# A change to a kernel

A Trainium2 kernel in Tile for eight cores. Each change is traced through the code before it is run; then its result is given, and at the end why.

## The inputs

From the reference program:

~~~python
kernel_name = 'mk_adaln_d1_jaxref_r4_555c22'
~~~

The reference program's inputs, by name, type and shape, before any split over the cores:

~~~text
L0_attn_x: bfloat16 [4, 512, 512]
L0_attn_Wq: bfloat16 [512, 2048]
L0_attn_bq: bfloat16 [2048]
L0_attn_Wk: bfloat16 [512, 2048]
L0_attn_bk: bfloat16 [2048]
L0_attn_Wv: bfloat16 [512, 2048]
L0_attn_bv: bfloat16 [2048]
L0_attn_Wo: bfloat16 [2048, 512]
L0_attn_bo: bfloat16 [512]
L0_ffn_gate_weight: bfloat16 [8, 512]
L0_ffn_w_gate: bfloat16 [8, 352, 512]
L0_ffn_w_up: bfloat16 [8, 352, 512]
L0_ffn_w_down: bfloat16 [8, 512, 352]
L0_ffn_sw_gate: bfloat16 [704, 512]
L0_ffn_sw_up: bfloat16 [704, 512]
L0_ffn_sw_down: bfloat16 [512, 704]
L0_c: bfloat16 [4, 512]
L0_wmod: bfloat16 [512, 3072]
~~~

## The kernel

This version passes the check below.

~~~python
from contextlib import ExitStack
import concourse.bass as bass
from concourse import mybir
from concourse.libnrt import PhysicalAddress, get_dma_mask_from_physical, logical_to_physical_core_id
BF = mybir.dt.bfloat16
F32 = mybir.dt.float32
I32 = mybir.dt.int32
ACT = mybir.ActivationFunctionType
ALU = mybir.AluOpType
AX = mybir.AxisListType
PSUM = bass.MemoryType.PSUM
ALL = [list(range(8))]
MESH = ("core_a", "core_b", "hbm")
P = 128
def phys_of(arm, rank):
    lg = arm.logical - arm.logical % 8 + rank
    return logical_to_physical_core_id(lg, arm.node_id_4, trn_type="TRN2")
def route(arm, rank):
    phys = phys_of(arm, rank)
    pa = PhysicalAddress.from_phys(phys, node_id=arm.node_id_4)
    return dict(pid=pa.pnc, routing_id=pa.rid, dma_engine_mask=get_dma_mask_from_physical(arm.pa.phys, phys))
def engines(arm, src, dst):
    return bin(get_dma_mask_from_physical(phys_of(arm, src), phys_of(arm, dst))).count("1")
def input_shard_spec():
    return {
        "L0_attn_x": (("core_a", "core_b"), None, None),
        "L0_c": (("core_a", "core_b"), None),
        "L0_attn_Wq": (None, "hbm"),
        "L0_attn_bq": ("hbm",),
        "L0_attn_Wk": (None, "hbm"),
        "L0_attn_bk": ("hbm",),
        "L0_attn_Wv": (None, "hbm"),
        "L0_attn_bv": ("hbm",),
        "L0_ffn_w_gate": (MESH, None, None),
        "L0_ffn_w_up": (MESH, None, None),
        "L0_ffn_w_down": (MESH, None, None),
        "L0_ffn_sw_gate": (MESH, None),
        "L0_ffn_sw_up": (MESH, None),
        "L0_ffn_sw_down": (None, MESH),
    }
def kernel(tc, ins, outs):
    nc = tc.nc
    out = outs[0]
    x_d = ins["L0_attn_x"]
    wq_d, wk_d, wv_d, wo_d = (ins["L0_attn_" + k] for k in ("Wq", "Wk", "Wv", "Wo"))
    bq_d, bk_d, bv_d, bo_d = (ins["L0_attn_" + k] for k in ("bq", "bk", "bv", "bo"))
    gw_d = ins["L0_ffn_gate_weight"]
    wmod_d, c_d = ins["L0_wmod"], ins["L0_c"]
    pid_s = nc.sync.partition_id()
    pid_v = nc.vector.partition_id()
    pid_g = nc.gpsimd.partition_id()
    SC = 1.0 / (128.0 ** 0.5)
    with ExitStack() as top:
        top.enter_context(tc.manual_schedule())
        pool = lambda name, bufs=1, **k: top.enter_context(tc.tile_pool(name=name, bufs=bufs, **k))
        per = pool("per")
        dram = pool("drm", space=bass.MemoryType.DRAM)
        w8 = pool("w8")
        xpool = pool("x2p")
        bab = pool("bab")
        px_ = pool("pexp", bufs=3)
        sp = pool("small", bufs=8)
        dp = pool("diag", bufs=2)
        pA = pool("pA", bufs=3, space=PSUM)
        pT = pool("pT", bufs=2, space=PSUM)
        pO = pool("pO", bufs=2, space=PSUM)
        pY = pool("pY", bufs=1, space=PSUM)
        gu = [[per.tile([P, 8, 2, 440], BF, name="gu%d%d" % (a, z)) for z in range(2)] for a in range(2)]
        wd = per.tile([P, 8, 3, 512], BF, name="wd")
        wdr = dram.tile([8, 56, 512], BF, name="wdr")
        recd = dram.tile([4, 512, 512], BF, name="recd")
        wdc = per.tile([112, 4, 512], BF, name="wdc")
        ident = per.tile([P, P], BF, name="ident")
        maskb = per.tile([P, 512], BF, name="maskb")
        gab = per.tile([P, 512], F32, name="gab")
        gbb = per.tile([P, 512], F32, name="gbb")
        modc = per.tile([P, 16], F32, name="modc")
        gwT = per.tile([P, 4, 8], BF, name="gwT")
        sc2 = per.tile([P, 4, 2], BF, name="sc2")
        mh = per.tile([P, 1], F32, name="mh")
        mh2 = per.tile([P, 2], F32, name="mh2")
        kT = per.tile([P, 8, 512], BF, name="kT")
        vv = per.tile([P, 4, 1024], BF, name="vv")
        kTp = per.tile([P, 8, 512], BF, name="kTp")
        vvp = per.tile([P, 4, 1024], BF, name="vvp")
        qT = per.tile([P, 16, 32, 8], BF, name="qT")
        oT = per.tile([P, 16, 256], BF, name="oT")
        xp = per.tile([P, 2, 512], BF, name="xp")
        bor = per.tile([1, 512], BF, name="bor")
        one1 = per.tile([1, P], BF, name="one1")
        cxs = ExitStack()
        class Unit:
            def __init__(self, pr, u):
                self.pr, self.u = pr, u
                self.kk, self.vv = (kT, vv) if pr < 4 else (kTp, vvp)
                self.ib = 1 if u else 0
                self.heads = (2 * pr, 2 * pr + 1) if u == 0 else (2 * pr + u - 1,)
                self.nz = len(self.heads)
                self.w = 512 if u else 256
            def logits(self, heat):
                w = self.w
                self.s = s = pA.tile([P, 512], F32, name="s", tag="a")
                for _ in range(heat):
                    nc.tensor.matmul(s[:], lhsT=ident[:], rhs=maskb[:], start=True, stop=True)
                for z, h in enumerate(self.heads):
                    nc.tensor.matmul(s[:, z * w:(z + 1) * w], lhsT=qT[:, h, self.ib * 16:(self.ib + 1) * 16, :].rearrange("p a b -> p (a b)"),
                                     rhs=self.kk[:, h % 8, 0:w], start=True, stop=True)
            def rowmax(self):
                self.nm = sp.tile([P, 2], F32, name="nm", tag="nm")
                w = self.w
                for z in range(self.nz):
                    x = self.s[:, z * w:(z + 1) * w]
                    nc.vector.tensor_tensor_reduce(out=x, in0=x, in1=maskb[:, 512 - w:512], scale=-1.0, scalar=3e38, op0=ALU.add, op1=ALU.min,
                                                   accum_out=self.nm[:, z:z + 1])
            def exps(self):
                self.sm = sp.tile([P, 2], F32, name="sm", tag="sm")
                self.p = px_.tile([P, 512], BF, name="p", tag="p")
                w = self.w
                for z in range(self.nz):
                    nc.scalar.activation(self.p[:, z * w:(z + 1) * w], self.s[:, z * w:(z + 1) * w], ACT.Exp, scale=-1.0, bias=self.nm[:, z:z + 1], accum_out=self.sm[:, z:z + 1])
            def recip(self):
                self.rs = sp.tile([P, 2], F32, name="rs", tag="rs")
                nc.vector.reciprocal(self.rs[:, 0:self.nz], self.sm[:, 0:self.nz])
            def diag(self):
                self.dg = dp.tile([P, 2, P], BF, name="dg", tag="dg")
                for z in range(self.nz):
                    nc.vector.tensor_scalar(out=self.dg[:, z, :], in0=ident[:], scalar1=self.rs[:, z:z + 1], scalar2=None, op0=ALU.mult)
            def turn(self):
                self.t = pT.tile([P, 4, P], F32, name="t", tag="t")
                for q in range(4):
                    nc.tensor.matmul(self.t[:, q, :], lhsT=self.p[:, q * P:(q + 1) * P], rhs=self.dg[:, q * P // self.w, :], start=True, stop=True)
            def turned(self, k):
                self.ts = px_.tile([P, 4, P], BF, name="ts", tag="ts")
                if k % 2 == 0 or k > 13 and k % 3:
                    nc.scalar.copy(self.ts[:], self.t[:])
                else:
                    nc.vector.tensor_copy(self.ts[:], self.t[:])
            def values(self):
                nsb = self.w // P
                if self.u < 2:
                    Unit.o = pO.tile([P, 2, P], F32, name="o", tag="o")
                for z, h in enumerate(self.heads):
                    for sb in range(nsb):
                        nc.tensor.matmul(Unit.o[:, h % 2, :], lhsT=self.vv[:, sb, (h % 8) * P:(h % 8 + 1) * P], rhs=self.ts[:, z * nsb + sb, :],
                                         start=(sb == 0), stop=(sb == nsb - 1))
            def valued(self):
                if self.u != 1:
                    nc.scalar.copy(oT[:, 2 * self.pr:2 * self.pr + 2, self.ib * P:(self.ib + 1) * P], Unit.o[:])
        with ExitStack() as ph1:
            ppool = lambda name, bufs=1, **k: ph1.enter_context(tc.tile_pool(name=name, bufs=bufs, **k))
            b4 = ppool("b4")
            e = ppool("early")
            cT = e.tile([P, 4], BF, name="cT")
            with nc.allow_non_contiguous_dma(reason="small"):
                nc.scalar.dma_start(out=cT[:], in_=c_d[0].rearrange("(n p) -> p n", p=P))
                bkc = e.tile([P, 8], BF, name="bkc")
                bqc = e.tile([P, 8], BF, name="bqc")
            xs = bab.tile([P, 4, 512], BF, name="xs", tag="bA")
            xv = x_d[0].rearrange("(n p) d -> p n d", p=P)
            for z in range(2):
                nc.sync.dma_start(out=xs[:, 2 * z:2 * z + 2, :], in_=xv[:, 2 * z:2 * z + 2, :])
            wmv = wmod_d.rearrange("(n p) f -> p n f", p=P)
            def load_wm(g, tag):
                w = (bab if tag == "bB" else b4).tile([P, 4, 512], BF, name="wm%d" % g, tag=tag)
                nc.sync.dma_start(out=w[:], in_=wmv[:, :, g * 512:(g + 1) * 512])
                return w
            wm0 = load_wm(0, "bB")
            wm1 = load_wm(1, "bC")
            with nc.allow_non_contiguous_dma(reason="small"):
                nc.sync.dma_start(out=bkc[:], in_=bk_d.rearrange("(n p) -> p n", p=P))
            wk = w8.tile([P, 4, 1024], BF, name="wk", tag="wA")
            wv = w8.tile([P, 4, 1024], BF, name="wv", tag="wB")
            wq = w8.tile([P, 4, 1024], BF, name="wq", tag="wC")
            nc.sync.dma_start(out=wk[:], in_=wk_d.rearrange("(n p) f -> p n f", p=P))
            nc.sync.dma_start(out=wv[:], in_=wv_d.rearrange("(n p) f -> p n f", p=P))
            nc.gpsimd.memset(ident[:], 0.0)
            nc.gpsimd.affine_select(out=ident[:], in_=ident[:], compare_op=ALU.not_equal, fill=1.0, base=0,
                                    pattern=[[-1, P]], channel_multiplier=1)
            nc.gpsimd.memset(mh[:], -0.5)
            nc.gpsimd.memset(maskb[:, 0:256], 0.0)
            nc.gpsimd.memset(mh2[:, 0:1], -0.25)
            nc.gpsimd.memset(mh2[:, 1:2], -0.5)
            nc.gpsimd.memset(one1[:], 1.0)
            it = e.tile([P, 1], I32, name="it")
            it2 = e.tile([P, 1], I32, name="it2")
            nc.gpsimd.iota(it[:], pattern=[[0, 1]], base=0, channel_multiplier=1)
            si = e.tile([P, 256], BF, name="si")
            nc.gpsimd.iota(si[:], pattern=[[1, 256]], base=0, channel_multiplier=0, allow_small_or_imprecise_dtypes=True)
            zero = qT[:, 0:2].rearrange("p a b c -> p (a b c)")
            nc.vector.memset(zero, 0.0)
            heat = pY.tile([P, 512], F32, name="heat", tag="y")
            def warm(n):
                for _ in range(n):
                    nc.tensor.matmul(heat[:], lhsT=zero[:, 0:P], rhs=zero, start=True, stop=True)
            warm(10)
            cf = e.tile([P, 4], F32, name="cf")
            ce = e.tile([P, 4], F32, name="ce")
            stats = e.tile([P, 4, 6], F32, name="stats")
            mv = e.tile([P, 4, 2], F32, name="mv")
            rstd = e.tile([P, 4], F32, name="rstd")
            xn = b4.tile([P, 4, 512], BF, name="xn", tag="bD")
            hT = e.tile([P, 4, 512], BF, name="hT")
            def mod_cols(w, slot, plus1):
                ps = pO.tile([P, 4], F32, name="pmc", tag="o")
                for m in range(4):
                    for k in range(4):
                        for q in range(2):
                            nc.tensor.matmul(ps[:, m:m + 1], lhsT=w[:, k, m * P:(m + 1) * P], rhs=sc2[:, k, q:q + 1],
                                             start=(k == 0 and q == 0), stop=(k == 3 and q == 1))
                def evac():
                    nc.vector.tensor_scalar(out=modc[:, slot * 4:slot * 4 + 4], in0=ps[:], scalar1=0.5, scalar2=plus1, op0=ALU.mult, op1=ALU.add)
                return evac
            def mod_rows(w, dst, half, sg, ps):
                for k in range(4):
                    for q in range(2):
                        nc.tensor.matmul(ps[:], lhsT=sc2[:, k, q:q + 1].to_broadcast([P, P]), rhs=w[:, k, :], start=(k == 0 and q == 0), stop=(k == 3 and q == 1))
                    if k == 1:
                        yield
                nc.vector.tensor_scalar(out=sg, in0=ps[:], scalar1=0.0, scalar2=0.5, op0=ALU.is_ge, op1=ALU.subtract)
                nc.scalar.activation(dst[:], ps[:], ACT.Abs, scale=half)
                yield
                nc.scalar.activation(dst[:], dst[:], ACT.Relu, bias=mh2[:, int(half == 1.0):int(half == 1.0) + 1])
                yield
                nc.vector.scalar_tensor_tensor(out=dst[:], in0=dst[:], scalar=0.5 * half, in1=sg, op0=ALU.add, op1=ALU.mult)
                yield
            if True:
                nc.scalar.activation(ce[:], cT[:], ACT.Tanh, scale=0.5)
                silu = [lambda: nc.vector.scalar_tensor_tensor(out=cf[:], in0=ce[:], scalar=1.0, in1=cT[:], op0=ALU.add, op1=ALU.mult),
                        lambda: nc.vector.tensor_copy(sc2[:, :, 0], cf[:]),
                        lambda: nc.vector.tensor_sub(sc2[:, :, 1], cf[:], sc2[:, :, 0])]
                for z in range(2):
                    for n in (2 * z, 2 * z + 1):
                        nc.vector.bn_stats(out=stats[:, n, :], in_=xs[:, n, :])
                        if n < 3:
                            silu[n]()
                    for n in (2 * z, 2 * z + 1):
                        nc.vector.bn_aggr(out=mv[:, n, :], in_=stats[:, n, :])
                    zz = slice(2 * z, 2 * z + 2)
                    nc.vector.tensor_scalar(out=rstd[:, zz], in0=mv[:, zz, 1], scalar1=1e-5, scalar2=None, op0=ALU.add)
                    nc.gpsimd.tensor_tensor(out=rstd[:, zz], in0=rstd[:, zz], in1=mh[:].to_broadcast([P, 2]), op=ALU.pow)
                warm(6)
                ev = [mod_cols(wm0, 0, 0.0)]
                warm(2)
                ev.append(mod_cols(wm1, 1, 1.0))
                for n in range(4):
                    nc.vector.tensor_scalar(out=xn[:, n, :], in0=xs[:, n, :], scalar1=mv[:, n, 0:1], scalar2=rstd[:, n:n + 1],
                                            op0=ALU.subtract, op1=ALU.mult)
                    if n > 1:
                        ev[n - 2]()
                for hc in range(4):
                    tp = (pT if hc < 2 else pA).tile([P, 512], BF, name="tp", tag="t" if hc < 2 else "a")
                    for n in range(4):
                        nc.tensor.transpose(tp[:, n * P:(n + 1) * P], xn[:, n, hc * P:(hc + 1) * P], ident[:])
                    if hc % 2:
                        nc.vector.tensor_scalar(out=hT[:, hc, :], in0=tp[:], scalar1=modc[:, 4 + hc:5 + hc], scalar2=modc[:, hc:hc + 1],
                                                op0=ALU.mult, op1=ALU.add)
                    else:
                        nc.scalar.activation(hT[:, hc, :], tp[:], ACT.Identity, bias=modc[:, hc:hc + 1], scale=modc[:, 4 + hc:5 + hc])
                nc.vector.tensor_scalar(out=it2[:], in0=it[:], scalar1=3, scalar2=3, op0=ALU.arith_shift_right, op1=ALU.logical_shift_left)
                tf = e.tile([P, 2], F32, name="tf")
                nc.vector.tensor_tensor(out=it2[:], in0=it2[:], in1=it[:], op=ALU.add)
                nc.vector.tensor_copy(tf[:, 0:1], it2[:])
                nc.vector.tensor_scalar(out=tf[:, 1:2], in0=tf[:, 0:1], scalar1=8.0, scalar2=None, op0=ALU.add)
                tj = e.tile([P, 1], F32, name="tj")
                nc.vector.tensor_copy(tj[:], tf[:, bass.ds(pid_v % 2, 1)])
                nc.vector.tensor_scalar(out=maskb[:, 256:512], in0=si[:], scalar1=tj[:], scalar2=-1e30, op0=ALU.is_gt, op1=ALU.mult)
                with nc.allow_non_contiguous_dma(reason="small"):
                    nc.gpsimd.dma_start(out=bqc[:], in_=bq_d.rearrange("(n p) -> p n", p=P))
                bvb = e.tile([P, 1024], BF, name="bvb")
                nc.gpsimd.dma_start(out=bvb[:], in_=bv_d.rearrange("(o f) -> o f", o=1).to_broadcast([P, 1024]))
                bkf = e.tile([P, 8], F32, name="bkf")
                bqf = e.tile([P, 8], F32, name="bqf")
                bqs = e.tile([P, 8], F32, name="bqs")
                nc.vector.tensor_copy(bkf[:], bkc[:])
                nc.vector.tensor_copy(bqf[:], bqc[:])
                nc.vector.tensor_scalar(out=bqs[:], in0=bqc[:], scalar1=SC, scalar2=None, op0=ALU.mult)
            hTr = e.tile([P, 2, 4, 256], BF, name="hTr")
            jg = pid_g % 2
            nc.gpsimd.tensor_copy(hTr[:, 0], hT[:, :, bass.ds(jg * 256, 256)])
            nc.gpsimd.tensor_copy(hTr[:, 1], hT[:, :, bass.ds(256 - jg * 256, 256)])
            raws = []
            for a in range(2):
                wr, ws = ins["L0_ffn_" + ("w_gate", "w_up")[a]], ins["L0_ffn_" + ("sw_gate", "sw_up")[a]]
                raw = bab.tile([P, 4, 512], BF, name="raw%d" % a, tag="b" + "AB"[a])
                raws.append(raw)
                nc.sync.dma_start(out=raw[:, 0:2, :], in_=wr[0, 0:256].rearrange("(n p) h -> p n h", p=P))
                nc.sync.dma_start(out=raw[0:96, 2, :], in_=wr[0, 256:352])
                nc.sync.dma_start(out=raw[96:128, 2, :], in_=ws[0:32])
                nc.sync.dma_start(out=raw[0:56, 3, :], in_=ws[32:88])
            rawd = b4.tile([P, 4, 512], BF, name="rawd", tag="bC")
            nc.sync.dma_start(out=rawd[:, :, 0:352], in_=ins["L0_ffn_w_down"][0].rearrange("(n p) f -> p n f", p=P))
            nc.sync.dma_start(out=rawd[:, :, 352:440], in_=ins["L0_ffn_sw_down"].rearrange("(n p) f -> p n f", p=P))
            nc.sync.dma_start(out=wq[:], in_=wq_d.rearrange("(n p) f -> p n f", p=P))
            gwr = e.tile([8, 512], BF, name="gwr")
            nc.gpsimd.dma_start(out=gwr[:], in_=gw_d[:, :])
            nc.gpsimd.dma_start(out=bor[:], in_=bo_d.rearrange("(o f) -> o f", o=1))
            xr = x_d[0].rearrange("(i r z) d -> i r z d", i=2, r=16)
            for ib in range(2):
                nc.sync.dma_start(out=xp[:, ib, :], in_=xr[ib][:, bass.ds((pid_s % 2) * 8, 8), :])
            cx = cxs.enter_context(tc.collective(
                replica_groups=ALL, sems=9,
                shared_outs=[kTp[:], vvp[:], wd[:], wdr[:]] + [gu[a][z][:] for a in range(2) for z in range(2)]))
            def swap(i, dst, src):
                for arm in tc.SwitchCoreId([mybir.EngineType.Pool]):
                    to = route(arm, (arm.logical % 8) ^ 1)
                    cx.remote_dma(dst[:].rearrange("p a b -> p (a b)"), src[:].rearrange("p a b -> p (a b)"), remote_sem=cx.sems[i], **to)
            for h in range(8):
                ps = pA.tile([P, 512], F32, name="pk", tag="a")
                for k in range(4):
                    nc.tensor.matmul(ps[:], lhsT=wk[:, k, h * P:(h + 1) * P], rhs=hT[:, k, :], start=(k == 0), stop=(k == 3))
                nc.scalar.activation(kT[:, h, :], ps[:], ACT.Identity, bias=bkf[:, h:h + 1])
            wov = wo_d.rearrange("(z n p) f -> z p n f", p=P, z=2)
            wo0 = w8.tile([P, 8, 512], BF, name="wo0", tag="wA")
            nc.sync.dma_start(out=wo0[:], in_=wov[bass.ds(pid_s % 2, 1)].squeeze(0))
            swap(0, kTp, kT)
            waits = []
            def gather_gu(hz, mg, si_):
                for a in range(2):
                    tp = pT.tile([P, 2, 512], BF, name="tp2", tag="t")
                    for z in range(2):
                        for n in range(4):
                            w = 128 if n < 3 else 56
                            nc.tensor.transpose(tp[:, z, n * P:n * P + w], raws[a][0:w, n, (2 * hz + z) * P:(2 * hz + z + 1) * P], ident[0:w, 0:w])
                    if a:
                        nc.vector.tensor_copy(mg[:, 2 * a:2 * a + 2], tp[:, :, 0:440])
                    else:
                        nc.scalar.copy(mg[:, 2 * a:2 * a + 2], tp[:, :, 0:440])
                    inc = cx.remote_dma_broadcast_einops(gu[a][hz][:].rearrange("p r k f -> p r (k f)"), mg[:, 2 * a:2 * a + 2].rearrange("p k f -> p (k f)"),
                                                         remote_sem=cx.sems[si_ + a], repeat="R p f -> S p R f")
                    waits.append((cx.sems[si_ + a], inc, gu[a][hz][:]))
            mgu0 = b4.tile([P, 4, 440], BF, name="mgu0", tag="bD")
            gather_gu(0, mgu0, 2)
            for n in range(4):
                for cc in range(2):
                    ps = pA.tile([P, 512], F32, name="pv", tag="a")
                    for k in range(4):
                        nc.tensor.matmul(ps[:], lhsT=hT[:, k, n * P:(n + 1) * P], rhs=wv[:, k, cc * 512:(cc + 1) * 512], start=(k == 0), stop=(k == 3))
                    nc.vector.tensor_tensor(out=vv[:, n, cc * 512:(cc + 1) * 512], in0=ps[:], in1=bvb[:, cc * 512:(cc + 1) * 512], op=ALU.add)
            swap(1, vvp, vv)
            mgu1 = xpool.tile([P, 4, 440], BF, name="mgu1", tag="x2")
            gather_gu(1, mgu1, 4)
            wo1 = [bab.tile([P, 4, 512], BF, name="wo1%d" % z, tag="b" + "AB"[z]) for z in range(2)]
            wov1 = wov[bass.ds((pid_s + 1) % 2, 1)].squeeze(0)
            for z in range(2):
                nc.sync.dma_start(out=wo1[z][:], in_=wov1[:, 4 * z:4 * z + 4, :])
            wo = [wo0[:, h, :] for h in range(8)] + [wo1[h // 4][:, h % 4, :] for h in range(8)]
            mdw = w8.tile([P, 8, 512], BF, name="mdw", tag="wB")
            md = mdw[:, 0:4]
            nc.sync.dma_start(out=mdw[:, 4:8, :], in_=wmv[:, :, 4 * 512:5 * 512])
            wm4 = mdw[:, 4:8]
            wm3 = load_wm(3, "bD")
            def queries(half):
                for c2 in range(4):
                    ps = (pY if half else pA).tile([P, 2, 8, 32], F32, name="pq", tag="y" if half else "a")
                    for z in range(2):
                        cb = 2 * c2 + z
                        for k in range(4):
                            nc.tensor.matmul(ps[:, z].rearrange("p a b -> p (a b)"), lhsT=wq[:, k, cb * P:(cb + 1) * P], rhs=hTr[:, half, k, :],
                                             start=(k == 0), stop=(k == 3))
                    dst = qT[:, half * 8:half * 8 + 8]
                    for z in range(2):
                        cb = 2 * c2 + z
                        if c2 % 2:
                            nc.vector.tensor_scalar(out=dst[:, :, :, cb], in0=ps[:, z], scalar1=bqf[:, cb:cb + 1], scalar2=SC, op0=ALU.add, op1=ALU.mult)
                        else:
                            nc.scalar.activation(dst[:, :, :, cb], ps[:, z], ACT.Identity, bias=bqs[:, cb:cb + 1], scale=SC)
                    yield
            for _ in queries(0):
                pass
            def rest():
                for n in range(4):
                    w = 128 if n < 3 else 56
                    tp = pT.tile([P, 512], BF, name="tp3", tag="t")
                    for z in range(4):
                        nc.tensor.transpose(tp[0:w, z * P:(z + 1) * P], rawd[:, z, n * P:n * P + w], ident[:])
                    if n % 2 == 0:
                        nc.vector.tensor_copy(md[0:w, n, :], tp[0:w, :])
                    else:
                        nc.scalar.copy(md[0:w, n, :], tp[0:w, :])
                    if n % 2:
                        yield
                wm2 = load_wm(2, "bC")
                yield from queries(1)
                for arm in tc.SwitchCoreId([mybir.EngineType.Pool]):
                    n = bin(route(arm, (arm.logical % 8) ^ 1)["dma_engine_mask"]).count("1")
                    for i, dst in enumerate((kTp, vvp)):
                        cx.wait_inc(cx.sems[i], n, acquire=[dst[:]])
                inc = cx.remote_dma_broadcast_einops(wd[:].rearrange("p r a f -> p r (a f)"), md[:, 0:3, :].rearrange("p a f -> p (a f)"), remote_sem=cx.sems[6], repeat="R p f -> S p R f")
                waits.append((cx.sems[6], inc, wd[:]))
                inc = cx.remote_dma_broadcast_einops(wdr[:], md[0:56, 3, :], remote_sem=cx.sems[7], repeat="R p f -> S R p f")
                waits.append((cx.sems[7], inc, wdr[:]))
                tp = pY.tile([P, 4, 8], BF, name="tpg", tag="y")
                for k in range(4):
                    nc.tensor.transpose(tp[:, k, :], gwr[:, k * P:(k + 1) * P], ident[0:8, 0:8])
                nc.vector.tensor_copy(gwT[:], tp[:])
                yield
                yield from mod_rows(wm2, gab, 1.0, e.tile([P, 512], BF, name="sg")[:], pY.tile([P, 512], F32, name="pmr", tag="y"))
                mod_cols(wm3, 2, 0.0)()
                yield
                mod_cols(wm4, 3, 1.0)()
                yield
            units = [Unit(pr, 0) for pr in range(4)] + [Unit(pr, u) for pr in range(2) for u in (1, 2)]
            units += [Unit(pr, 0) for pr in range(4, 8)] + [Unit(pr, u) for pr in range(2, 8) for u in (1, 2)]
            NU = len(units)
            def step(k):
                at = lambda i: units[i] if 0 <= i < NU else None
                if at(k + 3):
                    at(k + 3).logits(2 if k in (2, 3) else int(k in (4, 5, 6, 7) or k > 12))
                if at(k + 1):
                    at(k + 1).recip()
                if at(k + 2):
                    at(k + 2).exps()
                if at(k + 3):
                    at(k + 3).rowmax()
                if at(k - 1):
                    at(k - 1).values()
                if at(k):
                    at(k).turn()
                if at(k + 1):
                    at(k + 1).diag()
                if at(k - 1):
                    at(k - 1).valued()
                if at(k):
                    at(k).turned(k)
            fill = rest()
            HALF = 13
            def project(acc, ib, heads):
                for h in heads:
                    nc.tensor.matmul(acc[:], lhsT=oT[:, h, ib * P:(ib + 1) * P], rhs=wo[h], start=(h == 0), stop=False)
                if 15 in heads:
                    nc.tensor.matmul(acc[:], lhsT=one1[:], rhs=bor[:], start=False, stop=True)
            acc0 = None
            for k in range(-3, HALF + 1):
                if k < 0:
                    next(fill, None)
                step(k)
                if k >= 0:
                    next(fill, None)
                if k >= 6:
                    if acc0 is None:
                        acc0 = pY.tile([P, 512], F32, name="acc0", tag="y")
                    project(acc0, 0, (2 * k - 12, 2 * k - 11))
            for _ in fill:
                pass
        wm5 = w8.tile([P, 4, 512], BF, name="wm5", tag="wC")
        nc.sync.dma_start(out=wm5[:], in_=wmv[:, :, 5 * 512:6 * 512])
        for z, src in enumerate((kT, vv)):
            nc.sync.dma_start(out=recd[2 * z:2 * z + 2].rearrange("b t f -> (b t f)").rearrange("(p f) -> p f", p=P),
                              in_=src[:].rearrange("p a f -> p (a f)"))
        with ExitStack() as ph3:
            ppool = lambda name, bufs=1, **k: ph3.enter_context(tc.tile_pool(name=name, bufs=bufs, reuse_waits="tile", **k))
            F = ppool("ffn")
            g1 = ppool("g1", bufs=3)
            gl = ppool("gl", bufs=29)
            x2 = xpool.tile([P, 2, 512], F32, name="x2", tag="x2")
            guc = F.tile([P, 4, 2, 4, 2, 56], BF, name="guc")
            stats = F.tile([P, 2, 6], F32, name="st2")
            mv = F.tile([P, 2, 2], F32, name="mv2")
            rstd = F.tile([P, 2], F32, name="rstd2")
            xn = F.tile([P, 2, 512], BF, name="xn2")
            h2 = F.tile([P, 4, 256], BF, name="h2")
            cwb = F.tile([P, 2, 8, P], BF, name="cwb")
            def head(ib):
                acc = acc0
                if ib:
                    acc = pA.tile([P, 512], F32, name="acc", tag="a")
                    for h in range(0, 16, 4):
                        project(acc, ib, range(h, h + 4))
                        yield
                nc.vector.tensor_tensor(out=x2[:, ib, :], in0=acc[:], in1=gab[:], op=ALU.mult)
                if ib:
                    yield
                nc.gpsimd.tensor_tensor(out=x2[:, ib, :], in0=x2[:, ib, :], in1=xp[:, ib, :], op=ALU.add)
                yield
                nc.vector.bn_stats(out=stats[:, ib, :], in_=x2[:, ib, :])
                yield
                nc.vector.bn_aggr(out=mv[:, ib, :], in_=stats[:, ib, :])
                nc.vector.tensor_scalar(out=rstd[:, ib:ib + 1], in0=mv[:, ib, 1:2], scalar1=1e-5, scalar2=None, op0=ALU.add)
                nc.gpsimd.tensor_tensor(out=rstd[:, ib:ib + 1], in0=rstd[:, ib:ib + 1], in1=mh[:], op=ALU.pow)
                yield
                nc.vector.tensor_scalar(out=xn[:, ib, :], in0=x2[:, ib, :], scalar1=mv[:, ib, 0:1], scalar2=rstd[:, ib:ib + 1],
                                        op0=ALU.subtract, op1=ALU.mult)
                yield
                if ib:
                    yield
                    yield
                for q in range(2):
                    tp = pT.tile([P, 2, P], BF, name="tph", tag="t")
                    for z in range(2):
                        nc.tensor.transpose(tp[:, z, :], xn[:, ib, (2 * q + z) * P:(2 * q + z + 1) * P], ident[:])
                    for z in range(2):
                        hc = 2 * q + z
                        dst = h2[:, hc, ib * P:(ib + 1) * P]
                        if q:
                            nc.vector.tensor_scalar(out=dst, in0=tp[:, z, :], scalar1=modc[:, 12 + hc:13 + hc], scalar2=modc[:, 8 + hc:9 + hc],
                                                    op0=ALU.mult, op1=ALU.add)
                        else:
                            nc.scalar.activation(dst, tp[:, z, :], ACT.Identity, bias=modc[:, 8 + hc:9 + hc], scale=modc[:, 12 + hc:13 + hc])
                yield
                lg = pT.tile([P, 8], F32, name="lg", tag="t")
                for k in range(4):
                    nc.tensor.matmul(lg[:], lhsT=h2[:, k, ib * P:(ib + 1) * P], rhs=gwT[:, k, :], start=(k == 0), stop=(k == 3))
                T = lambda nm, w, dt=F32: F.tile([P, w], dt, name="%s%d" % (nm, ib))
                pr_, nmx, zs, top8, sel, cw = T("prb", 8), T("nmx", 1), T("zs", 1), T("top8", 8), T("sel", 8), T("cw", 8, BF)
                nc.vector.tensor_reduce(out=nmx[:], in_=lg[:], axis=AX.X, op=ALU.max, negate=True)
                nc.scalar.activation(pr_[:], lg[:], ACT.Exp, bias=nmx[:], accum_out=zs[:])
                yield
                nc.vector.reciprocal(zs[:], zs[:])
                nc.vector.tensor_scalar(out=pr_[:], in0=pr_[:], scalar1=zs[:], scalar2=None, op0=ALU.mult)
                if ib:
                    yield
                nc.vector.max(out=top8[:], in_=pr_[:])
                nc.vector.scalar_tensor_tensor(out=sel[:], in0=pr_[:], scalar=top8[:, 1:2], in1=pr_[:], op0=ALU.is_ge, op1=ALU.mult)
                nc.vector.tensor_scalar(out=zs[:], in0=top8[:, 0:1], scalar1=top8[:, 1:2], scalar2=1e-20, op0=ALU.add, op1=ALU.add)
                if ib:
                    yield
                nc.vector.reciprocal(zs[:], zs[:])
                nc.vector.tensor_scalar(out=cw[:], in0=sel[:], scalar1=zs[:], scalar2=None, op0=ALU.mult)
                yield
                if ib:
                    yield
                for q in range(2):
                    cps = pT.tile([P, 4, P], F32, name="cps", tag="t")
                    for z in range(4):
                        nc.tensor.matmul(cps[:, z, :], lhsT=cw[:, 4 * q + z:4 * q + z + 1].to_broadcast([P, P]), rhs=ident[:], start=True, stop=True)
                    nc.scalar.copy(cwb[:, ib, 4 * q:4 * q + 4, :], cps[:])
                yield
            chunks = [(a, 3) for a in range(4)] + [(r, k) for r in range(8) for k in range(3)]
            NC_ = len(chunks)
            def hidden(ib, idx):
                r, k = chunks[idx]
                M = 128 if k < 3 else 112
                hidden.n += 1
                wide = hidden.wide and hidden.n % 5 > 2
                ps = ((pT if ib else pO) if wide else pA).tile([P, 2, P], F32, name="gup", tag=("t" if ib else "o") if wide else "a")
                for a in range(2):
                    for hc in range(4):
                        if k < 3:
                            w = gu[a][hc // 2][:, r, hc % 2, k * P:(k + 1) * P]
                        else:
                            w = guc[:, r, a, hc].rearrange("p a b -> p (a b)")
                        nc.tensor.matmul(ps[0:M, a, :], lhsT=w, rhs=h2[:, hc, ib * P:(ib + 1) * P], start=(hc == 0), stop=(hc == 3))
                s = g1.tile([P, P], F32, name="sil", tag="sil")
                nc.scalar.activation(s[0:M, :], ps[0:M, 0, :], ACT.Tanh, scale=0.5)
                nc.vector.scalar_tensor_tensor(out=s[0:M, :], in0=s[0:M, :], scalar=1.0, in1=ps[0:M, 0, :], op0=ALU.add, op1=ALU.mult)
                g = gl.tile([P, P], BF, name="gg", tag="gg")
                def product():
                    nc.vector.tensor_tensor(out=g[0:M, :], in0=ps[0:M, 1, :], in1=s[0:M, :], op=ALU.mult)
                    if k < 3:
                        n = 128 if k < 2 else 96
                        nc.gpsimd.tensor_tensor(out=g[0:n, :], in0=g[0:n, :], in1=cwb[0:n, ib, r, :], op=ALU.mult)
                if hidden.last:
                    hidden.last()
                hidden.last = product
                return g
            hidden.last, hidden.n, hidden.wide = None, 0, False
            def down(y, idx, g, c0, c1):
                r, k = chunks[idx]
                M = 128 if k < 3 else 112
                nc.tensor.matmul(y[:, 0:c1 - c0], lhsT=g[0:M, :], rhs=wd[:, r, k, c0:c1] if k < 3 else wdc[:, r, c0:c1],
                                 start=(idx == 0), stop=(idx == NC_ - 1))
            pend = []
            y0 = pY.tile([P, 512], F32, name="y0", tag="y")
            def chunk0(lag):
                if chunk0.next < NC_:
                    pend.append((chunk0.next, hidden(0, chunk0.next)))
                    chunk0.next += 1
                while len(pend) > lag:
                    idx, g = pend.pop(0)
                    down(y0, idx, g, 0, 512)
            chunk0.next = 0
            h0 = head(0)
            h1 = head(1)
            LAG = 6
            next(h0)
            for sem, inc, dst in waits[0:4]:
                cx.wait_inc(sem, inc, acquire=[dst])
            def gucs():
                for a in range(2):
                    for z in range(2):
                        for par in range(2):
                            nc.gpsimd.tensor_copy(guc[:, :, a, 2 * z:2 * z + 2, par, :],
                                                  gu[a][z][:].rearrange("p (r b) k f -> p r b k f", b=2)[:, :, par, :, 384:440])
                            if par:
                                yield
            gc = gucs()
            for k in range(HALF + 1, NU + 1):
                step(k)
                next(h0, 0)
                next(gc, 0)
                if k == HALF + 3:
                    for sem, inc, dst in waits[4:]:
                        cx.wait_inc(sem, inc, acquire=[dst])
                    for q in range(2):
                        nc.gpsimd.dma_start(out=wdc[q * 56:(q + 1) * 56, :, :], in_=wdr[:].rearrange("(a b) p f -> b p a f", b=2)[q])
                if k >= HALF + 6:
                    chunk0(8)
            cxs.close()
            hidden.wide = True
            while next(h0, 0) is None or next(h1, 0) is None:
                chunk0(LAG)
            gbm = mod_rows(wm5, gbb, 0.5, kT[:, 0, :], pO.tile([P, 512], F32, name="pmr", tag="o"))
            while chunk0.next < NC_:
                next(gbm, 0)
                chunk0(LAG)
            ov = out.rearrange("b (i t) h -> i b t h", i=2)
            rv = recd[:].rearrange("b (i t) h -> i b t h", i=2)
            recv = recd[:].rearrange("b (i r j c) h -> b i r j c h", i=2, r=16, j=2)
            ob = w8.tile([P, 2, 512], BF, name="ob", tag="wC")
            with tc.collective(replica_groups=ALL, shared_outs=[recd[:]], sems=3) as cc:
                def send(i, ib, c0, c1, y):
                    w = c1 - c0
                    nc.vector.tensor_tensor(out=gab[:, c0:c1], in0=y[:, 0:w], in1=gbb[:, c0:c1], op=ALU.mult)
                    (nc.vector if ib else nc.gpsimd).tensor_tensor(out=ob[:, ib, c0:c1], in0=gab[:, c0:c1], in1=x2[:, ib, c0:c1], op=ALU.add)
                    for arm in tc.SwitchCoreId([mybir.EngineType.Pool]):
                        me = arm.logical % 8
                        cc.remote_dma(recv[me // 2, ib, :, me % 2, :, c0:c1], ob[:, ib, c0:c1], remote_sem=cc.sems[i], **route(arm, 0))
                        if me == 0:
                            cc.wait_inc(cc.sems[i], sum(engines(arm, r, 0) for r in range(8)), acquire=[rv[ib][:, :, c0:c1]])
                def store(ib, c0, c1):
                    nc.sync.dma_start(out=ov[ib][:, :, c0:c1], in_=rv[ib][:, :, c0:c1])
                ya = pO.tile([P, 256], F32, name="ya", tag="o")
                yb = pO.tile([P, 256], F32, name="yb", tag="o")
                gs = []
                done = 0
                for idx in range(NC_):
                    gs.append(hidden(1, idx))
                    if pend:
                        chunk0(max(0, len(pend) - 1))
                        if not pend:
                            send(0, 0, 0, 512, y0)
                    else:
                        for _ in range(2):
                            if done < idx - 4:
                                down(ya, done, gs[done], 0, 256)
                                done += 1
                hidden.last()
                early = 5
                for idx in range(early):
                    down(yb, idx, gs[idx], 256, 512)
                while done < NC_:
                    down(ya, done, gs[done], 0, 256)
                    done += 1
                store(0, 0, 512)
                send(1, 1, 0, 256, ya)
                for idx in range(early, NC_):
                    down(yb, idx, gs[idx], 256, 512)
                store(1, 0, 256)
                send(2, 1, 256, 512, yb)
                store(1, 256, 512)
~~~

## The check

Each version is built for the chip and then run in the instruction-level simulator with its race detector on. The run must end, and the outputs must be finite and agree with the reference within bounds. A version can fail by a data race, a semaphore race, a deadlock, NaN or inf, wrong values, a read of memory that it has not written, or a refusal by the build. The simulator fills memory that was never written with NaN and refuses most reads of bytes that still belong to an earlier tile. Tile gives a tile its slot at its first write; tiles of one tag take their slots in the order in which the code first writes them, while other ready work may be reordered; a deadlock over slots is found when the kernel is built. The race detector takes semaphore waits and drains, with what follows from them, as order. Queue order serves between TensorE's matmuls and transposes, except in the row-tile case below; on another engine it does not order a compute instruction's write after an earlier compute instruction's read, whatever the distance. It also counts as data races, when nothing orders them, two engines on one PSUM bank and 32-partition quadrant, reads included; two matmuls from different row tiles of one tiling mode into one bank and quadrant; and two Pool instructions in which different Q7 cores both read or both write the same 16 partitions, the cores being counted from each operand's start partition. A wait on an engine's compute instruction covers its earlier compute instructions. Most reads of SBUF or PSUM bytes last written under another tensor's name are refused, padding included.

## Change 1, to the kernel above

~~~diff
--- before.py
+++ after.py
@@ -75,10 +75,11 @@
         gab = per.tile([P, 512], F32, name="gab")
         gbb = per.tile([P, 512], F32, name="gbb")
         modc = per.tile([P, 16], F32, name="modc")
+        col, sg = (per.tile([P, 4], F32, name=nm) for nm in ("col", "sg"))
+        hl = per.tile([P, 2, 4], BF, name="hl")
         gwT = per.tile([P, 4, 8], BF, name="gwT")
         sc2 = per.tile([P, 4, 2], BF, name="sc2")
         mh = per.tile([P, 1], F32, name="mh")
-        mh2 = per.tile([P, 2], F32, name="mh2")
         kT = per.tile([P, 8, 512], BF, name="kT")
         vv = per.tile([P, 4, 1024], BF, name="vv")
         kTp = per.tile([P, 8, 512], BF, name="kTp")
@@ -124,24 +125,31 @@
             def diag(self):
                 self.dg = dp.tile([P, 2, P], BF, name="dg", tag="dg")
                 for z in range(self.nz):
-                    nc.vector.tensor_scalar(out=self.dg[:, z, :], in0=ident[:], scalar1=self.rs[:, z:z + 1], scalar2=None, op0=ALU.mult)
+                    nc.gpsimd.tensor_scalar(out=self.dg[:, z, :], in0=ident[:], scalar1=self.rs[:, z:z + 1], scalar2=None, op0=ALU.mult)
             def turn(self):
-                self.t = pT.tile([P, 4, P], F32, name="t", tag="t")
+                self.t = pT.tile([P, 512], F32, name="t", tag="t")
+                self.blocks, at = [], 0
                 for q in range(4):
-                    nc.tensor.matmul(self.t[:, q, :], lhsT=self.p[:, q * P:(q + 1) * P], rhs=self.dg[:, q * P // self.w, :], start=True, stop=True)
+                    f = 64 if (q + 1) * P % self.w == 0 else 0
+                    nc.tensor.matmul(self.t[:, at:at + P - f], lhsT=self.p[:, q * P:(q + 1) * P], rhs=self.dg[:, q * P // self.w, f:P], start=True, stop=True)
+                    self.blocks.append((f, at, at + P - f))
+                    at += P - f
             def turned(self, k):
-                self.ts = px_.tile([P, 4, P], BF, name="ts", tag="ts")
+                self.ts = px_.tile([P, 448], BF, name="ts", tag="ts")
+                n = self.blocks[-1][2]
                 if k % 2 == 0 or k > 13 and k % 3:
-                    nc.scalar.copy(self.ts[:], self.t[:])
+                    copy = nc.scalar.copy
                 else:
-                    nc.vector.tensor_copy(self.ts[:], self.t[:])
+                    copy = nc.vector.tensor_copy
+                copy(self.ts[:, 0:n], self.t[:, 0:n])
             def values(self):
                 nsb = self.w // P
                 if self.u < 2:
                     Unit.o = pO.tile([P, 2, P], F32, name="o", tag="o")
                 for z, h in enumerate(self.heads):
                     for sb in range(nsb):
-                        nc.tensor.matmul(Unit.o[:, h % 2, :], lhsT=self.vv[:, sb, (h % 8) * P:(h % 8 + 1) * P], rhs=self.ts[:, z * nsb + sb, :],
+                        f, a0, a1 = self.blocks[z * nsb + sb]
+                        nc.tensor.matmul(Unit.o[:, h % 2, f:P], lhsT=self.vv[:, sb, (h % 8) * P:(h % 8 + 1) * P], rhs=self.ts[:, a0:a1],
                                          start=(sb == 0), stop=(sb == nsb - 1))
             def valued(self):
                 if self.u != 1:
@@ -178,8 +186,6 @@
                                     pattern=[[-1, P]], channel_multiplier=1)
             nc.gpsimd.memset(mh[:], -0.5)
             nc.gpsimd.memset(maskb[:, 0:256], 0.0)
-            nc.gpsimd.memset(mh2[:, 0:1], -0.25)
-            nc.gpsimd.memset(mh2[:, 1:2], -0.5)
             nc.gpsimd.memset(one1[:], 1.0)
             it = e.tile([P, 1], I32, name="it")
             it2 = e.tile([P, 1], I32, name="it2")
@@ -210,18 +216,27 @@
                 def evac():
                     nc.vector.tensor_scalar(out=modc[:, slot * 4:slot * 4 + 4], in0=ps[:], scalar1=0.5, scalar2=plus1, op0=ALU.mult, op1=ALU.add)
                 return evac
-            def mod_rows(w, dst, half, sg, ps):
-                for k in range(4):
+            def mod_rows(w, dst, half, pool, tag):
+                ps = pO.tile([P, 4], F32, name="pmr", tag="o")
+                for m in range(4):
+                    for k in range(4):
+                        for q in range(2):
+                            nc.tensor.matmul(ps[:, m:m + 1], lhsT=w[:, k, m * P:(m + 1) * P], rhs=sc2[:, k, q:q + 1],
+                                             start=(k == 0 and q == 0), stop=(k == 3 and q == 1))
+                yield
+                nc.vector.tensor_scalar(out=sg[:], in0=ps[:], scalar1=0.0, scalar2=0.5, op0=ALU.is_ge, op1=ALU.subtract)
+                nc.vector.scalar_tensor_tensor(out=col[:], in0=ps[:], scalar=2.0, in1=sg[:], op0=ALU.mult, op1=ALU.mult)
+                yield
+                nc.gpsimd.tensor_scalar(out=col[:], in0=col[:], scalar1=0.5, scalar2=half, op0=ALU.max, op1=ALU.mult)
+                nc.gpsimd.tensor_tensor(out=col[:], in0=col[:], in1=sg[:], op=ALU.mult)
+                nc.gpsimd.tensor_copy(hl[:, 0, :], col[:])
+                nc.gpsimd.tensor_tensor(out=hl[:, 1, :], in0=col[:], in1=hl[:, 0, :], op=ALU.subtract)
+                yield
+                bc = pool.tile([P, 512], F32, name="bc", tag=tag)
+                for m in range(4):
                     for q in range(2):
-                        nc.tensor.matmul(ps[:], lhsT=sc2[:, k, q:q + 1].to_broadcast([P, P]), rhs=w[:, k, :], start=(k == 0 and q == 0), stop=(k == 3 and q == 1))
-                    if k == 1:
-                        yield
-                nc.vector.tensor_scalar(out=sg, in0=ps[:], scalar1=0.0, scalar2=0.5, op0=ALU.is_ge, op1=ALU.subtract)
-                nc.scalar.activation(dst[:], ps[:], ACT.Abs, scale=half)
-                yield
-                nc.scalar.activation(dst[:], dst[:], ACT.Relu, bias=mh2[:, int(half == 1.0):int(half == 1.0) + 1])
-                yield
-                nc.vector.scalar_tensor_tensor(out=dst[:], in0=dst[:], scalar=0.5 * half, in1=sg, op0=ALU.add, op1=ALU.mult)
+                        nc.tensor.matmul(bc[:, m * P:(m + 1) * P], lhsT=hl[:, q, m:m + 1].to_broadcast([P, P]), rhs=ident[:], start=(q == 0), stop=(q == 1))
+                nc.scalar.copy(dst[:], bc[:])
                 yield
             if True:
                 nc.scalar.activation(ce[:], cT[:], ACT.Tanh, scale=0.5)
@@ -393,8 +408,7 @@
                 for k in range(4):
                     nc.tensor.transpose(tp[:, k, :], gwr[:, k * P:(k + 1) * P], ident[0:8, 0:8])
                 nc.vector.tensor_copy(gwT[:], tp[:])
-                yield
-                yield from mod_rows(wm2, gab, 1.0, e.tile([P, 512], BF, name="sg")[:], pY.tile([P, 512], F32, name="pmr", tag="y"))
+                yield from mod_rows(wm2, gab, 1.0, pY, "y")
                 mod_cols(wm3, 2, 0.0)()
                 yield
                 mod_cols(wm4, 3, 1.0)()
@@ -599,7 +613,7 @@
             hidden.wide = True
             while next(h0, 0) is None or next(h1, 0) is None:
                 chunk0(LAG)
-            gbm = mod_rows(wm5, gbb, 0.5, kT[:, 0, :], pO.tile([P, 512], F32, name="pmr", tag="o"))
+            gbm = mod_rows(wm5, gbb, 0.5, pO, "o")
             while chunk0.next < NC_:
                 next(gbm, 0)
                 chunk0(LAG)
~~~

### Trace

1. The diff, hunk by hunk.
 - Persistent tiles: `col`, `sg` [128,4] F32 and `hl` [128,2,4] BF are added; `mh2` is removed, with its two memsets.
 - `diag` moves from Vector to Pool.
 - `turn` packs its four blocks, the last block of each head taking only query columns 64:128.
 - `turned` copies the packed prefix. `values` accumulates into `Unit.o[:, h % 2, f:P]`.
 - `mod_rows` computes columns in `pO` tag "o", clamps them on Vector and Pool, splits them into two bf16 parts, and broadcasts through `ident` into `bc` (`pY` "y", then `pO` "o").
 - `rest` loses one `yield`; both calls take new arguments.

2. Are the dropped queries really masked? `it2` is 16*(p//8) + p%8, plus 8 on odd cores. For p = 63 it is 112+7 = 119, or 127 on an odd core. The dropped keys are 128..255 of the causal 256. The mask is `is_gt` times -1e30, so every such key is masked for p < 64. In `exps` those entries underflow to exactly 0. With w = 512 the last block is keys 384..511, which is si 128..255 of `maskb[:, 256:512]`. Only exact zeros are dropped.

3. Block arithmetic. With w = 256, q = 0: f=0, columns 0:128; q=1: (2*128)%256 = 0, f=64, 128:192; q=2: 192:320; q=3: 320:384. So n = 384. With w = 512: 0:128, 128:256, 256:384, 384:448, so n = 448, the width of `ts`. The rhs `dg[:, q*P//w, f:P]` has 64 columns where the output has 64. Every column that `copy` reads has been written, and every `a0:a1` that `values` reads lies inside the copy. `self.blocks` belongs to the unit, set in step k and read in step k+1.

4. Accumulation in `o`. Does a narrower last matmul spoil a group? sb=0 always has f=0, so `start` covers all 128 columns. Later full blocks add to all of them, and the last adds to 64:128, whose bits are set. The Trainium skill's PSUM page says that `first_mm` clears the whole bank's bits, not the data, so the second head's start could only hurt a group still open. The first head's group has finished by then, as heads run one after another. Columns 0:64 are not written by the matmul that carries `stop`; the same page says that `last_mm` has no observable effect on hardware.

5. `diag` on Pool. Operands: `ident` BF and `rs` F32 in SBUF, output `dg` in SBUF; no PSUM, and all start at partition 0, so each Q7 core keeps its own 16 partitions. `rs` is written by Vector's `recip` earlier in the same step, and `dg` is read by PE in the next step's `turn`; those are Tile dependencies on named tiles. For nz = 1 only `dg[:, 0]` is written, and only index 0 is read.

6. Can Pool's collective waits now block `diag` for ever? The wait on `kTp` and `vvp` sits in fill call 7. The partner's two swaps come earlier on its own Pool queue, before its first `diag`, and depend on `kT` and `vv`. `waits[0:4]` need gathers that peers sent before any unit step. `waits[4:]`, at k = 16, need broadcasts issued in call 7. No peer send depends on a later local wait, so no cycle forms.

7. `mod_rows` values. Before: max(half|ps|, 0.5 half) times ±0.5. Now `col` = ps*2*sg = |ps|, then max with 0.5, times `half`, times `sg`: the same. `col[p, m]` is feature m*128+p; `bc[:, m*128+j]` sums `hl[p, q, m]` times ident[p, j], giving element j on every partition. High plus low bf16 keeps about 16 bits. For each m, q=0 starts and q=1 adds before the next m starts, so clearing the bank's bits loses nothing.

8. New operands. Vector's `scalar_tensor_tensor` has one PSUM input, `ps`, and `sg` in SBUF. Pool touches only `col`, `sg` and `hl`. `sg`, `col` and `hl` each get written before their first read. `bc` is read by ScalarE, which may read PSUM. `mh2` has no reader left. SBUF growth is a few dozen bytes, while the 1 KiB `sg` in `early` goes away.

9. The `pY` slot, one buffer: can `bc` come after `acc0`, which holds it until `head(0)`? Yields of `rest`: 2 from the transposes, 4 from `queries(1)`, then 7 after the `pmr` matmuls, 8 after Vector, 9 after Pool, 10 after `bc`. Calls: k=-3,-2,-1 are 1..3; k=0 is 4; k=3 is 7; k=6 is 10. At k=6 the order is `step(6)`, `next(fill, None)`, then `acc0 = pY.tile(...)` and `project`. So `bc` is written and copied just before `acc0`'s first write. With the old extra `yield` kept, it would have been call 11, after `acc0`; its removal closes this. `tpg`, the previous holder, is copied out in call 7.

10. `pO` in phase 1, two buffers. `pmr` is written after step 3, when unit 2's `o` is already copied. Step 4 gives unit 3 the other slot; call 8 reads `pmr`. Call 11 at k=7 writes `pmc` while the `o` of units 6 and 7 is open: two live. Call 12 follows step 8, where that `o` is copied. Never three live.

11. `pO` for `wm5`. `chunk0` runs at k=19..24, 6 calls. `h0` is exhausted by then (8 yields, 12 calls), and `h1` yields 18 times, so 24 chunks are done and 4 iterations remain. `gbm` needs exactly 4 calls to reach the copy into `gbb`: it gets them, and `gbb` is complete before `send`.

12. Slots in those iterations. Hidden 23 and 24 lie in "o"; the product of 23 is emitted inside hidden 24, so `pmr` takes its slot. Hidden 25 (25%5=0) uses `pA` and emits the product of 24. Segment 2 reads `pmr`; 26 and 27 use `pA`; segment 4 writes and copies `bc`; hidden 28 (28%5=3) takes an "o" slot. `ya` and `yb` come later, after `bc` is copied and 28's product is emitted. No slot is wanted while both are held.

13. Reuse of `col`, `sg`, `hl` by the second call: the first call's last reads are the k=6 matmuls, ordered by Tile's access history on the same tiles. `gab` is written at k=6 and first read in `head(0)`, at k=13's successor.

14. Weighing. No fault remains. The riskiest new access is `bc` in the single `pY` slot, closed by `next(fill, None)` standing before `acc0 = pY.tile(...)` at k=6; next is the exact count of 4 `gbm` calls. Some doubt stays over the Pool `tensor_scalar` form with a pointer scalar, on which the Trainium skill does not say. The forecast is that the version passes.

Verdict before the run: it passes the check (chance of passing: 83 in 100).

### Result

The version passed the check.

## Why change 1 passed

A near version deadlocked:

~~~text
concourse.bass_interp.DeadlockException: Deadlock detected!
Tile bc_2985 (needed by I-2986, InstMatmult from kernel.py::237) is waiting for a slot of tag 'y' of pool 'pY' (bufs=1); all of that tag's slots are held by acc0_2954.
If the tiles on a line above must be live at the same time, raise bufs= for their tag or give some of them another tag.
Core 0, ins I-2987, InstMatmult from kernel.py::237 deadlocked waiting for instruction I-2986, InstMatmult from kernel.py::237 to start in instruction I-2987
Core 0, ins I-2988, InstMatmult from kernel.py::237 deadlocked waiting for instruction I-2987, InstMatmult from kernel.py::237 to start in instruction I-2988
[cut]
~~~

From that version to this one:

~~~diff
--- before.py
+++ after.py
@@ -218,5 +218,5 @@
                 return evac
             def mod_rows(w, dst, half, pool, tag):
-                ps = pool.tile([P, 4], F32, name="pmr", tag=tag)
+                ps = pO.tile([P, 4], F32, name="pmr", tag="o")
                 for m in range(4):
                     for k in range(4):
@@ -226,7 +226,8 @@
                 yield
                 nc.vector.tensor_scalar(out=sg[:], in0=ps[:], scalar1=0.0, scalar2=0.5, op0=ALU.is_ge, op1=ALU.subtract)
-                nc.vector.tensor_scalar(out=col[:], in0=ps[:], scalar1=0.0, scalar2=0.5, op0=ALU.abs_max, op1=ALU.max)
-                yield
-                nc.vector.scalar_tensor_tensor(out=col[:], in0=col[:], scalar=half, in1=sg[:], op0=ALU.mult, op1=ALU.mult)
+                nc.vector.scalar_tensor_tensor(out=col[:], in0=ps[:], scalar=2.0, in1=sg[:], op0=ALU.mult, op1=ALU.mult)
+                yield
+                nc.gpsimd.tensor_scalar(out=col[:], in0=col[:], scalar1=0.5, scalar2=half, op0=ALU.max, op1=ALU.mult)
+                nc.gpsimd.tensor_tensor(out=col[:], in0=col[:], in1=sg[:], op=ALU.mult)
                 nc.gpsimd.tensor_copy(hl[:, 0, :], col[:])
                 nc.gpsimd.tensor_tensor(out=hl[:, 1, :], in0=col[:], in1=hl[:, 0, :], op=ALU.subtract)
@@ -408,5 +409,4 @@
                     nc.tensor.transpose(tp[:, k, :], gwr[:, k * P:(k + 1) * P], ident[0:8, 0:8])
                 nc.vector.tensor_copy(gwT[:], tp[:])
-                yield
                 yield from mod_rows(wm2, gab, 1.0, pY, "y")
                 mod_cols(wm3, 2, 0.0)()
~~~

The place most easily broken is the single buffer of `pY`, tag "y", which `bc` must leave before `acc0` takes it. `acc0` holds it through all of `project(acc0, ...)` until `head(0)` has read it.

The calls decide. `rest()` yields twice in its transposes and four times in `queries(1)`. Call 7 writes `tpg`, copies it to `gwT`, and runs straight into the `pmr` matmuls. Call 8 is Vector's part, call 9 Pool's, call 10 writes `bc` and copies it to `dst`. Calls 1 to 3 fall at k=-3 to -1, so call 10 falls at k=6. There `next(fill, None)` stands before `acc0 = pY.tile(...)`.

The near version keeps a `yield` between the `gwT` copy and `yield from mod_rows(wm2, gab, 1.0, pY, "y")`. `bc` then comes in call 11, at k=7, with `acc0` already first written. The message says so: `bc_2985` waits for tag 'y', "all of that tag's slots are held by acc0_2954". `bc` precedes later `project` matmuls on TensorE, so `acc0` cannot finish first.

The rule comes from the settled slot rule and the message: one buffer, filled in code order of first writes. The second use fits too: four chunks remain and `gbm` needs four calls.

On a chip. No chip run of this version is shown, and a pass in the simulator leaves that open.

The trace in hindsight. The forecast was right. Step 9 decided it: its call count puts `bc` in call 10 at k=6, and it foresaw call 11 with the `yield` kept, exactly the near version's deadlock. Step 6 has a false premise; no conclusion is false. Recounted: 384 and 448 packed columns, 8 and 18 head yields, 24 chunks before `gbm`, four left. Step 6 took the collective waits for waits on Pool's queue that could block `diag`; `cx.wait_inc` here only declares a count, executes nothing and holds no engine, and later accesses of the `acquire` buffers wait. Its order of sends stands. Step 14's doubt over Pool's `tensor_scalar` with a pointer scalar is settled for the build and simulator only. No step relied on left-out lines.

To carry over. When a generator that fills work between steps writes a tile in a one-buffer tag, count its calls up to that write against the call after which a long-lived tile of the tag is first written; one `yield` more or less can swap them.
